# A change to a kernel

A Trainium2 kernel in raw Bass. Each change is traced through the code before it is run; then its result is given, and at the end why.

## The inputs

The reference program's inputs, by name, type and shape:

~~~text
x: float32 [64, 128, 128]
ctx_512: float32 [64, 77, 64]
L0_attn_W_in: float32 [512, 128]
L0_attn_b_in: float32 [512]
L0_attn_W_x: float32 [40, 256]
L0_attn_b_x: float32 [40]
L0_attn_W_dt: float32 [256, 8]
L0_attn_b_dt: float32 [256]
L0_attn_A_log: float32 [256, 16]
L0_attn_D: float32 [256]
L0_attn_W_out: float32 [128, 256]
L0_attn_b_out: float32 [128]
L0_xattn_ln1_g: float32 [128]
L0_xattn_ln1_b: float32 [128]
L0_xattn_ln2_g: float32 [128]
L0_xattn_ln2_b: float32 [128]
L0_xattn_a1_wq: float32 [16, 128, 32]
L0_xattn_a1_wk: float32 [16, 128, 32]
L0_xattn_a1_wv: float32 [16, 128, 32]
L0_xattn_a1_li1_w: float32 [512, 128]
L0_xattn_a1_li1_b: float32 [128]
L0_xattn_a1_lnx_g: float32 [128]
L0_xattn_a1_lnx_b: float32 [128]
L0_xattn_a1_lny_g: float32 [128]
L0_xattn_a1_lny_b: float32 [128]
L0_xattn_a1_ln3_g: float32 [128]
L0_xattn_a1_ln3_b: float32 [128]
L0_xattn_a1_li2_w: float32 [128, 512]
L0_xattn_a1_li2_b: float32 [512]
L0_xattn_a1_li3_w: float32 [512, 128]
L0_xattn_a1_li3_b: float32 [128]
L0_xattn_a2_wq: float32 [16, 128, 32]
L0_xattn_a2_wk: float32 [16, 64, 32]
L0_xattn_a2_wv: float32 [16, 64, 32]
L0_xattn_a2_li1_w: float32 [512, 128]
L0_xattn_a2_li1_b: float32 [128]
L0_xattn_a2_lnx_g: float32 [128]
L0_xattn_a2_lnx_b: float32 [128]
L0_xattn_a2_lny_g: float32 [64]
L0_xattn_a2_lny_b: float32 [64]
L0_xattn_a2_ln3_g: float32 [128]
L0_xattn_a2_ln3_b: float32 [128]
L0_xattn_a2_li2_w: float32 [128, 512]
L0_xattn_a2_li2_b: float32 [512]
L0_xattn_a2_li3_w: float32 [512, 128]
L0_xattn_a2_li3_b: float32 [128]
L0_ffn_W_r: float32 [128, 128]
L0_ffn_W_k: float32 [128, 128]
L0_ffn_W_v: float32 [128, 128]
L0_ffn_mu_r: float32 [128]
L0_ffn_mu_k: float32 [128]
L1_attn_q1_w: float32 [128, 128]
L1_attn_k1_w: float32 [128, 128]
L1_attn_k2_w: float32 [128, 128]
L1_attn_gw_w: float32 [1, 8]
L1_attn_sw_w: float32 [1, 8]
L1_attn_c_proj_w: float32 [128, 128]
L1_xattn_Wq: float32 [128, 128]
L1_xattn_bq: float32 [128]
L1_xattn_Wk: float32 [64, 128]
L1_xattn_bk: float32 [128]
L1_xattn_Wv: float32 [64, 128]
L1_xattn_bv: float32 [128]
L1_xattn_Wo: float32 [128, 128]
L1_xattn_bo: float32 [128]
L1_ffn_centroids: float32 [8, 128]
L1_ffn_gamma: float32 [8, 128]
L1_ffn_beta: float32 [8, 128]
L1_ffn_W1: float32 [8, 512, 128]
L1_ffn_b1: float32 [8, 512]
L1_ffn_W2: float32 [8, 128, 512]
L1_ffn_b2: float32 [8, 128]
~~~

## The kernel

This version passes the check below. Parts that the changes do not touch are left out, as marked.

~~~python
from contextlib import ExitStack
import numpy as np
import concourse.bass as bass
from concourse import mybir
F32 = mybir.dt.float32
BF16 = mybir.dt.bfloat16
ALU = mybir.AluOpType
ACT = mybir.ActivationFunctionType
AX = mybir.AxisListType
T = 128
C = 128
P = 128
GROUP = 4
GT = GROUP * T
EPS = 1e-5
def needed(count):
    return not (isinstance(count, int) and count <= 0)
def bcast(ap, dim, n):
    shape = list(ap.shape)
    return ap.unsqueeze(dim).broadcast_to(shape[:dim] + [n] + shape[dim:])
def by_batch(ap):
    return ap.rearrange("p (b n) -> p b n", b=GROUP)
# ... lines 23 to 27 left out
class Phase:
    def __init__(self, nc, name):
        self.nc, self.name = nc, name
    def __enter__(self):
        self.stack, self.sems = ExitStack(), []
        return self
    def sb(self, name, shape, dt=F32):
        return self.stack.enter_context(self.nc.sbuf_tensor(f"{self.name}_{name}", shape, dt))
    def bank(self, name):
        return self.stack.enter_context(self.nc.psum_tensor(f"{self.name}_{name}", [P, 512], F32))
    def sem(self, name):
        s = self.nc.alloc_semaphore(name=f"{self.name}_{name}")
        self.sems.append(s)
        return s
# ... lines 42 to 48 left out
class Weights:
    def __init__(self):
        self.at, self.n, self.parts = {}, 0, []
    def add(self, name, a):
        a = np.asarray(a)
        assert a.ndim == 2 and a.shape[0] <= P
        self.at[name] = (self.n, a.shape)
        self.parts.append(a)
        self.n += a.shape[1]
    def packed(self):
        out = np.zeros((P, self.n), np.float32)
        for (at, shape), a in zip(self.at.values(), self.parts):
            out[: shape[0], at : at + shape[1]] = a
        return out
    def view(self, tile, name):
        at, (rows, cols) = self.at[name]
        return tile[0:rows, at : at + cols]
# ... lines 66 to 69 left out
    dve.sem_inc(mark, 1)
    for b in range(GROUP):
        dve.bn_aggr(mv[:, b, :], stats[:, b, :]).then_inc(done, 1)
def inv_std(pool, power, mv, rstd, done, base):
    pool.tensor_scalar(rstd, mv[:, :, 1], EPS, None, ALU.add).then_inc(done, 1)
    pool.wait_ge(done, base + 1)
    pool.tensor_tensor(rstd, rstd, power, ALU.pow).then_inc(done, 1)
def normalise(dve, dst, src, mv, rstd):
    for b in range(GROUP):
# ... lines 79 to 111 stand in the diff
        stats = ph.sb("stats", [P, GROUP, 6])
# ... lines 113 to 156 stand in the diff
            sp.dma_start(xT[:, 0, :], env["xT"][:, 0:GT]).then_inc(xT_in[0], 16)
# ... lines 158 to 354 stand in the diff
                        o = pool.tensor_copy(parts[q:q + 32, slot, :], rest[q:q + 32, :])
                    o.then_inc(split, 1)
                    pool.wait_ge(split, at + 3)
                    pool.tensor_tensor(rest[64:96, :], rest[64:96, :], parts[64:96, slot, :], ALU.subtract)\
                        .then_inc(split, 1)
# ... lines 360 to 390 stand in the diff
    D = 32
    HD = 16 * D
    TK = T if own else env["S"]
    CK = C if own else env["CTX"]
    NT = HD // P
    N = NG * GROUP
    SCALE = float(D) ** -0.5
    with Phase(nc, name) as ph:
        wt = ph.sb("wt", [P, w.n])
        V = lambda k: w.view(wt, k)
        ident, wq, wk, wv, wo, bor, gx, bx, gy, by, sel = (V(k) for k in (
            "ident", "wq", "wk", "wv", "wo", "bor", "gx", "bx", "gy", "by", "sel"))
        bias_q, bias_k, bias_v = ph.sb("bias_q", [P, NT]), ph.sb("bias_k", [P, NT]), ph.sb("bias_v", [P, HD])
        pick = ph.sb("pick", [P, 4, P], BF16)
# ... lines 405 to 407 left out
        xT = ph.sb("xT", [P, GT])
# ... lines 409 to 428 left out
        sb = ph.bank("sums")
        pj = [ph.bank(f"proj{i}") for i in range(2)]
        (loaded, bias_mm, folded, power_set, s1_mm, max_ready, split_ready, turn_mm, nmT_ready, s2_mm, exp_ready,
         mask_ready, sum_mm, ln_ready, rinv_ready, pv_mm, oT_ready, out_mm, out_read, vec, pool_step, x1_normed,
         x1_ready, xin_ready, x1b_ready, proj_mm, by_act, by_dve, xc_ready) = (ph.sem(k) for k in (
# ... lines 434 to 437 left out
        ctx_in = [ph.sem(f"ctx_in{i}") for i in range(2)]
        mark = ph.sem("mark")
# ... lines 440 to 444 left out
        NJ = len(jobs)
        FIRST = NJ - 3 * NT
        N_ACT = sum(e == "act" for *_, e in jobs)
        N_DVE = NJ - N_ACT
        VEC = 4 * GROUP
# ... lines 450 to 463 left out
        def bank_free(n, g):
            if n >= 2:
                return emptied(n - 2, g)
            last = NJ - 1 if (NJ - 1) % 2 == n else NJ - 2
            return emptied(last, g - 1)
        def run(eng, head, step):
            head(0, 0, None, None)
            step(0, 0, range(GROUP))
            for g in range(1, NG + 1):
                step(g, g % 2, range(GROUP))
        def there(g, ahead):
            return not isinstance(g, int) or g + ahead < NG
        def lagged(g, p, lag, slot):
            n = g * GROUP + (p - lag)
            if isinstance(n, int) and not 0 <= n < N:
                return None
            return n, (g if p >= lag else g - 1), (p - lag) % GROUP, slot if p >= lag else 1 - slot
        @block.sync
        def _(sp):
            sp.dma_start(wt[:, :], wd).then_inc(loaded, 16)
            if not own:
                def fetch(g, slot):
                    if needed((g - 1) * NJ):
                        sp.wait_ge(proj_mm, (g - 1) * NJ)
                    sp.dma_start(ctx_t[0:TK, slot], env["ctx"][:, bass.ds(g * GROUP, GROUP), :]).then_inc(ctx_in[slot], 16)
# ... lines 489 to 495 left out
        def _(pe):
# ... lines 497 to 500 left out
            pe.matmul(pj[1][:, 0:HD], V("by128"), wv).then_inc(bias_mm, 1)
            pe.wait_ge(folded, FOLDED)
            def job(g, slot, n):
                what, i, _ = jobs[n]
                bank = pj[n % 2]
# ... lines 506 to 534 left out
            def first_scores(n, b, s):
                for j in range(NT):
                    for r in range(4):
                        rows = slice(32 * r, 32 * r + 32)
# ... lines 539 to 541 left out
            def second_scores(n, b, s):
                for j in range(NT):
                    for r in range(4):
                        rows = slice(32 * r, 32 * r + 32)
                        pe.matmul(sc[r][0:TK, j * T:(j + 1) * T], pick[rows, j, 0:TK], nmT[rows, b % 2, :],
                                  start=True, stop=False)
                    for r in range(4):
                        rows = slice(32 * r, 32 * r + 32)
# ... lines 550 to 615 left out
        def _(act):
# ... lines 617 to 619 left out
            def empty(g, slot, n):
# ... lines 621 to 623 left out
                bank = pj[n % 2]
# ... lines 625 to 843 left out
            def step(g, slot, rng):
                for p in rng:
                    if there(g, 1):
                        head(g + 1, 1 - slot, p)
                    if now := lagged(g, p, 4, slot):
                        n, gv, b, s = now
                        pool.wait_ge(out_read, n + 1)
                        pool.tensor_tensor(XC[:, n, :], XC[:, n, :], XB[:, n, :], ALU.add).then_inc(xc_ready, 1)
                    if own and (now := lagged(g, p, 2, slot)):
                        n, _, b, s = now
                        masked(n, b)
            run(pool, lambda g, slot, p, at: head(g, slot, p), step)
def narrow_attention_phase(nc, env, name, wd, w):
    X, NG = env["X"], env["NG"]
    TK, CK = env["S"], env["CTX"]
    D, H = 8, 16
    N = NG * GROUP
    SCALE = float(D) ** -0.5
    N_ACT = 6
    VEC = 2 * GROUP
# ... lines 864 to 866 left out
        V = lambda k: w.view(wt, k)
        ident, wq, wk, wv, wo, sel, own_head = (V(k) for k in ("ident", "wq", "wk", "wv", "wo", "sel", "own_head"))
# ... lines 869 to 871 left out
        pick = ph.sb("pick", [P, 4, P], BF16)
# ... lines 873 to 875 left out
        xT = ph.sb("xT", [P, GT])
# ... lines 877 to 894 left out
        sb = ph.bank("sums")
        pj = [ph.bank(f"proj{i}") for i in range(2)]
# ... lines 897 to 907 left out
        def run(eng, head, step):
            for what in JOBS:
                head(0, 0, what)
            step(0, 0, range(GROUP), True)
            step(1, 1, range(GROUP), True)
            for g in range(2, NG - 1):
                step(g, g % 2, range(GROUP), True)
            step(NG - 1, 1, range(GROUP), False)
            step(NG, 0, range(GROUP), False)
            step(NG + 1, 1, range(2), False)
# ... lines 918 to 921 left out
        def lagged(g, p, lag, slot):
            n = g * GROUP + (p - lag)
            if isinstance(n, int) and not 0 <= n < N:
                return None
            return n, (g if p >= lag else g - 1), (p - lag) % GROUP, slot if p >= lag else 1 - slot
# ... lines 927 to 931 left out
            def fetch(g, slot):
                if needed((g - 1) * 4):
                    sp.wait_ge(proj_mm, (g - 1) * 4)
                sp.dma_start(cT[0:CK, slot], env["ctxT"][:, bass.ds(g * (GROUP * TK), GROUP * TK)])\
                    .then_inc(ctx_in[slot], 16)
# ... lines 937 to 1099 left out
            dve.tensor_tensor(bias_o[:, :], pj[1][:, 0:C], V("bor")[:, 0:C], ALU.add).then_inc(setup, 1)
# ... lines 1101 to 1179 left out
def mlp_phase(nc, env, name, wd, w, last):
    X, XB, XC, NG = env["X"], env["XB"], env["XC"], env["NG"]
    U = 2
    with Phase(nc, name) as ph:
        wt = ph.sb("wt", [P, w.n])
        V = lambda k: w.view(wt, k)
        ident, w2, b2, w3, b3r, g3, be3 = (V(k) for k in ("ident", "w2", "b2", "w3", "b3r", "g3", "be3"))
# ... lines 1187 to 1198 left out
        yp = [ph.bank(f"yp{u}") for u in range(U)]
# ... lines 1200 to 1203 left out
        VEC = 4 * GROUP
# ... lines 1205 to 1325 left out
def channel_mix_phase(nc, env, name, wd, w):
    X, NG = env["X"], env["NG"]
    U = 2
    with Phase(nc, name) as ph:
        wt = ph.sb("wt", [P, w.n])
        V = lambda k: w.view(wt, k)
        ident, wr, wr_prev, wk, wk_prev, wv, mu_r, mu_k = (V(k) for k in (
            "ident", "wr", "wr_prev", "wk", "wk_prev", "wv", "mu_r", "mu_k"))
        xc = ph.sb("xc", [P, U, GROUP, C])
        xT = ph.sb("xT", [P, U, GROUP, T + 1])
# ... lines 1336 to 1349 left out
        VEC = 2 * GROUP + 1
# ... lines 1351 to 1452 left out
def linear_attention_phase(nc, env, name, wd, w):
    X, XC, NG = env["X"], env["XC"], env["NG"]
    H, D = 16, 8
    BIG = 40.0
    N = NG * GROUP
    BH = GROUP * H
    SETUP = 4
    VEC = 2 * GROUP
    PJ, N_ACT, N_DVE = 8, 16, 15
# ... lines 1462 to 1464 left out
        V = lambda k: w.view(wt, k)
        ident, wq, wk, wk2, gw, sw, wo, tri, tri0, up, own_head = (V(k) for k in (
            "ident", "wq", "wk", "wk2", "gw", "sw", "wo", "tri", "tri0", "up", "own_head"))
        neg = ph.sb("neg", [P, P])
        xc = ph.sb("xc", [P, GROUP, C])
        xT = ph.sb("xT", [P, GT])
# ... lines 1471 to 1497 left out
        pj = [ph.bank(f"proj{i}") for i in range(2)]
# ... lines 1499 to 1507 left out
        def run(eng, head, step):
            for half in HALVES:
                head(0, 0, half)
            step(0, 0, True)
            with eng.Fori(1, NG - 2, 2) as g:
                step(g, 1, True)
                step(g + 1, 0, True)
            step(NG - 1, 1, False)
            step(NG, 0, False)
        def lagged(g, p, lag, slot):
            n = g * GROUP + (p - lag)
            if isinstance(n, int) and not 0 <= n < N:
                return None
            return n, (g if p >= lag else g - 1), (p - lag) % GROUP, slot if p >= lag else 1 - slot
# ... lines 1522 to 1852 left out
def experts_phase(nc, env, name, wd, w, out):
    X, NG, E = env["X"], env["NG"], env["E"]
    NF = 4
    F = NF * P
    with Phase(nc, name) as ph:
        wt = ph.sb("wt", [P, w.n])
        V = lambda k: w.view(wt, k)
        ident, cen, gamma, beta, w1, b1, w2, b2, rank = (V(k) for k in (
            "ident", "cen", "gamma", "beta", "w1", "b1", "w2", "b2", "rank"))
# ... lines 1862 to 1864 left out
        xT = ph.sb("xT", [P, GT])
# ... lines 1866 to 1881 left out
        yp = [ph.bank(f"out{i}") for i in range(2)]
# ... lines 1883 to 1891 left out
        VEC = 4 * GROUP
# ... lines 1893 to 1897 left out
        D = NF - A
# ... lines 1899 to 1901 left out
        def run(head, step, tail):
            def go(eng):
                head(0, 0)
                step(0, 0, NG > 1)
                if NG > 2:
                    with eng.Fori(1, NG - 2, 2) as g:
                        step(g, 1, True)
                        step(g + 1, 0, True)
                if NG > 1:
                    step(NG - 1, 1, False)
                tail(NG - 1, 1)
            return go
# ... lines 1914 to 2007 left out
        def _(act):
# ... lines 2009 to 2029 left out
            def step(g, slot, more):
                for e in range(E):
                    i = g * E + e
                    if needed(i - 1):
                        act.wait_ge(y_mm, i - 1)
                    for j in range(NF):
                        if RELU[j] == "act":
                            act.wait_ge(hid_mm, i * NF + j + 1)
                            act.activation(hid[:, e % 2, j, :], hp[j][:, :], ACT.Relu,
                                           bias=bias1[:, e * NF + j:e * NF + j + 1]).then_inc(hid_act, 1)
                    if more:
                        head_part(g + 1, 1 - slot, e)
            run(head, step, lambda g, slot: None)(act)
        @block.vector
        def _(dve):
# ... lines 2045 to 2049 left out
            def head_part(g, slot, e):
# ... lines 2051 to 2061 left out
                if e == 3:
# ... lines 2063 to 2075 left out
                    dve.tensor_tensor(key[:, :, :], key[:, :, :], bcast(rank, 1, GROUP), ALU.mult).then_inc(gate_step, 1)
                    dve.wait_ge(gate_step, at + 3)
                    dve.tensor_reduce(kbest[:, :], key[:, :, :], AX.X, ALU.max).then_inc(gate_step, 1)
# ... lines 2079 to 2090 left out
            def add_expert(i, k, slot):
                dve.wait_ge(y_mm, i + 1)
# ... lines 2093 to 2109 left out
            def step(g, slot, more):
                for e in range(E):
                    i = g * E + e
                    if needed(i - 1):
                        dve.wait_ge(y_mm, i - 1)
# ... lines 2115 to 2136 left out
        def _(pool):
            pool.memset(power[:, :], -0.5).then_inc(power_set, 1)
            pool.wait_ge(power_set, 1)
            def head_part(g, slot, e):
                if e == 0:
                    if needed(g - 1):
                        pool.wait_ge(acc_ready, g - 1)
                    pool.tensor_copy(xc[:, slot], X[:, bass.ds(g * GROUP, GROUP), :]).then_inc(xc_ready, 1)
# ... lines 2145 to 2153 left out
            def step(g, slot, more):
                if not (isinstance(g, int) and g == 0):
                    finish(g - 1)
                if more:
                    head_part(g + 1, 1 - slot, 0)
            run(head, step, lambda g, slot: finish(g))(pool)
PHASES = ("ssm", "self", "mlp1", "cross", "mlp2", "mix", "gla", "narrow", "experts")
def decoder_kernel(nc, dram, weights, NB, S, CTX, E, out, phases=PHASES):
    ctx = ExitStack()
    with ctx:
        X, XB, XC = (ctx.enter_context(nc.sbuf_tensor(n, [P, NB, C], F32)) for n in ("X", "XB", "XC"))
        env = {"X": X, "XB": XB, "XC": XC, "NG": NB // GROUP, "S": S, "CTX": CTX, "E": E}
# ... lines 2166 to 2187 left out
        if "experts" in phases:
            experts_phase(nc, env, "experts", *W("experts"), result)
def columns(v):
    return np.ascontiguousarray(np.asarray(v).reshape(-1, P).T)
def rows(v, times=1):
    return np.tile(np.asarray(v), (P, times))
def tiles(m):
    k = m.shape[0] // P
    return np.ascontiguousarray(np.asarray(m).reshape(k, P, -1).transpose(1, 0, 2)).reshape(P, -1)
def lay_out_weights(i):
    f = {k: np.asarray(v) for k, v in i.items()}
    ident = np.eye(P, dtype=np.float32)
    at = np.arange(P)
    out = {}
    w = out["ssm"] = Weights()
    a = lambda k: f["L0_attn_" + k]
    w.add("ident", ident)
    w.add("w_in", a("W_in").T)
    w.add("b_in", columns(a("b_in")))
    R = a("W_dt").shape[1]
# ... lines 2208 to 2213 stand in the diff
    w.add("b_dt", columns(a("b_dt")))
# ... lines 2215 to 2221 stand in the diff
        a = lambda n: f["L0_xattn_" + k + n]
        flat = lambda m: m.transpose(1, 0, 2).reshape(m.shape[1], -1)
        w.add("ident", ident)
        w.add("wq", flat(a("wq")))
        w.add("wk", flat(a("wk")))
        w.add("wv", flat(a("wv")))
        w.add("wo", tiles(a("li1_w")))
        w.add("bor", rows(a("li1_b")))
        w.add("gx", a("lnx_g")[:, None])
        w.add("bx", a("lnx_b")[:, None])
        w.add("gy", a("lny_g")[:, None])
        w.add("by", a("lny_b")[:, None])
        w.add("by128", np.repeat(a("lny_b")[:, None], P, axis=1))
        w.add("sel", ((at[:, None] % 32 < 8) & (at[:, None] % 4 == np.arange(4)[None, :])).astype(np.float32))
        if kind == "self":
            w.add("g1r", rows(f["L0_xattn_ln1_g"]))
            w.add("be1r", rows(f["L0_xattn_ln1_b"]))
            w.add("mask", (at[:, None] > at[None, :]).astype(np.float32))
# ... lines 2240 to 2292 left out
    E, F, _ = a("W1").shape
# ... lines 2294 to 2314 left out
        w.parts = None
# ... lines 2316 to 2328 left out
~~~

## The check

Each version is built for the chip and then run in the instruction-level simulator with its race detector on. The run must end, and the outputs must be finite and agree with the reference within bounds. A version can fail by a data race, a semaphore race, a deadlock, NaN or inf, wrong values, a read of memory that it has not written, or a refusal by the build. The simulator fills memory that was never written with NaN and refuses most reads of bytes that still belong to an earlier tile.

## Change 1, to the kernel above

~~~diff
--- before.py
+++ after.py
@@ -79,33 +79,37 @@
         op = dve.tensor_scalar(dst(b), src(b), mv[:, b, 0:1], rstd[:, b:b + 1], ALU.subtract, ALU.mult)
     return op
 def ssm_phase(nc, env, name, wd, w):
-    X, NG = env["X"], env["NG"]
+    X, XB, XC, NG = env["X"], env["XB"], env["XC"], env["NG"]
     N = 16
-    HT = 2 * GT
-    LAGS = 6
+    U = 8
+    UNIT = 4 * GT
+    QUADS = 4 * NG
+    PJ, N_ACT, DT, SPLIT, YS = 10, 9, 4, 5, 2
+    VEC = 2 * GROUP
+    SETUP = 7
     with Phase(nc, name) as ph:
         wt = ph.sb("wt", [P, w.n])
         V = lambda k: w.view(wt, k)
-        ident, w_in, b_in, w_x, b_x, w_dt, b_dt, a_log, d_skip, w_out, bor, pick = (V(k) for k in (
-            "ident", "w_in", "b_in", "w_x", "b_x", "w_dt", "b_dt", "a_log", "d_skip", "w_out", "bor", "pick"))
+        ident, w_in, b_in, w_x, b_x, b_xB, w_dt, b_dt, a_log, d_skip, w_out, bor, pick, block32 = (V(k) for k in (
+            "ident", "w_in", "b_in", "w_x", "b_x", "b_xB", "w_dt", "b_dt", "a_log", "d_skip", "w_out", "bor", "pick",
+            "block32"))
         RX = w_x.shape[1] // 2
         xT = ph.sb("xT", [P, 2, GT])
         xi = ph.sb("xi", [P, 2, 2, GT])
         zs = ph.sb("zs", [P, 2, 2, GT])
         dbc = ph.sb("dbc", [P, GT])
+        Bt = ph.sb("Bt", [P, GROUP * N])
         rest = ph.sb("rest", [P, GT])
         parts = ph.sb("parts", [96, 2, GT], BF16)
-        spread = ph.sb("spread", [96, 32, P], BF16)
+        spread = ph.sb("spread", [96, N, P], BF16)
         dtr = ph.sb("dtr", [P, 2, GT])
         spl = ph.sb("spl", [P, 2, GT])
         delta = ph.sb("delta", [P, 2, 2, GT])
-        dx = ph.sb("dx", [P, 2, 2, GT])
+        dx = ph.sb("dx", [P, 2, GT])
+        dxT = ph.sb("dxT", [P, 2, 2, GROUP, P])
         nega = ph.sb("nega", [P, 2 * N])
-        dA = ph.sb("dA", [P, 2, HT])
-        Bs = ph.sb("Bs", [P, 2, GT])
-        dBx = ph.sb("dBx", [P, 2, HT])
-        h = ph.sb("h", [P, HT])
-        hC = ph.sb("hC", [P, 2, HT])
+        skip = ph.sb("skip", [P, 2, P])
+        dA = ph.sb("dA", [P, 2, UNIT])
         yg = ph.sb("yg", [P, 2, GT])
         xr = ph.sb("xr", [P, GROUP, C])
         r = ph.sb("r", [P, GROUP, C])
@@ -113,44 +117,48 @@
         mv = ph.sb("mv", [P, GROUP, 2])
         rstd = ph.sb("rstd", [P, GROUP])
         power = ph.sb("power", [P, GROUP])
-        bp = [ph.bank(f"b{i}") for i in range(2)]
-        cp = [ph.bank(f"c{i}") for i in range(2)]
+        db = ph.stack.enter_context(nc.psum_tensor(f"{name}_db", [P, UNIT], F32))
         yp = [ph.bank(f"y{i}") for i in range(2)]
+        cp = ph.bank("c")
         pj = ph.bank("pj")
-        op = ph.bank("op")
-        (loaded, x_in, setup, power_set, proj_mm, proj_read, dbc_ready, split, dt_ready, dx_ready,
-         spread_mm, Bs_ready, dA_ready, dBx_ready, h_ready, hC_ready, y_mm, y_step, out_mm, xr_ready, r_ready, vec,
-         pool_step, x_out) = (ph.sem(k) for k in (
-             "loaded", "x_in", "setup", "power_set", "proj_mm", "proj_read", "dbc_ready", "split",
-             "dt_ready", "dx_ready", "spread_mm", "Bs_ready", "dA_ready", "dBx_ready", "h_ready",
-             "hC_ready", "y_mm", "y_step", "out_mm", "xr_ready", "r_ready", "vec", "pool_step", "x_out"))
+        (loaded, x_in, setup, power_set, proj_mm, proj_read, Bt_ready, split, dt_ready, dx_ready, diag_ready, C_mm,
+         C_ready, dA_ready, dB_mm, h_ready, hC_dve, hC_pool, y_mm, y_step, out_mm, xr_ready, r_ready, vec, pool_step,
+         x_out) = (ph.sem(k) for k in (
+             "loaded", "x_in", "setup", "power_set", "proj_mm", "proj_read", "Bt_ready", "split", "dt_ready", "dx_ready",
+             "diag_ready", "C_mm", "C_ready", "dA_ready", "dB_mm", "h_ready", "hC_dve", "hC_pool", "y_mm", "y_step",
+             "out_mm", "xr_ready", "r_ready", "vec", "pool_step", "x_out"))
         xT_in = [ph.sem(f"xT_in{i}") for i in range(2)]
-        PJ = 7
-        DT = 4
-        SPLIT = 5
-        VEC = 2 * GROUP
-        YS = 3
-        SETUP = 4
         mark = ph.sem("mark")
         block = ph.block()
-        def lagged(g, p, lag, slot):
-            i = g * N + (p - lag)
-            if isinstance(i, int) and not 0 <= i < NG * N:
+        def diag(slot, b):
+            return XB[:, 16 * slot + 4 * b:16 * slot + 4 * b + 4, :]
+        def c_wide(q, k):
+            return XB[:, 32 + 16 * (q % 2) + 4 * k:32 + 16 * (q % 2) + 4 * k + 4, :]
+        def states(first, p):
+            return XC[:, first + 16 * (p % 2):first + 16 * (p % 2) + 16, :]
+        def of_batch(tile, b):
+            return tile[:, b * GT:(b + 1) * GT].rearrange("p (k t) -> p k t", k=4)
+        def of_state(ap, k):
+            return ap.rearrange("p (b k) t -> p b k t", k=4)[:, :, k, :]
+        def lagged(g, p, lag):
+            u = g * U + (p - lag)
+            if isinstance(u, int) and not 0 <= u < NG * U:
                 return None
-            return i, (p - lag) % N, slot if p >= lag else 1 - slot
-        def first(g):
-            return isinstance(g, int) and g == 0
-        def run(eng, head, step):
-            for p in range(N):
+            return u, (p - lag) % U, g if p >= lag else g - 1
+        def there(g):
+            return not (isinstance(g, int) and not 0 <= g < NG)
+        def run(eng, head, ahead, step):
+            for p in range(U):
                 head(0, 0, p)
-            step(0, 0, range(N), NG > 1)
-            if NG > 2:
-                with eng.Fori(1, NG - 2, 2) as g:
-                    step(g, 1, range(N), True)
-                    step(g + 1, 0, range(N), True)
-            if NG > 1:
-                step(NG - 1, 1, range(N), False)
-            step(NG, 0, range(LAGS), False)
+            ahead()
+            step(0, 0)
+            with eng.Fori(1, NG - 2, 2) as g:
+                step(g, 1)
+                step(g + 1, 0)
+            step(NG - 1, 1)
+            step(NG, 0)
+        def more(g):
+            return not (isinstance(g, int) and g >= NG - 1)
         @block.sync
         def _(sp):
             sp.dma_start(wt[:, :], wd).then_inc(loaded, 16)
@@ -158,197 +166,280 @@
             sp.dma_start(xT[:, 1, :], env["xT"][:, GT:2 * GT]).then_inc(xT_in[1], 16)
             sp.dma_start(X[:, :, :], env["x"]).then_inc(x_in, 16)
             def fetch(g, slot):
-                sp.wait_ge(proj_mm, (g - 1) * PJ - 3)
+                sp.wait_ge(proj_mm, (g - 2) * PJ + 8)
                 sp.dma_start(xT[:, slot, :], env["xT"][:, bass.ds(g * GT, GT)]).then_inc(xT_in[slot], 16)
-            if NG > 2:
-                with sp.Fori(2, NG - 1, 2) as g:
-                    fetch(g, 0)
-                    fetch(g + 1, 1)
+            with sp.Fori(2, NG - 1, 2) as g:
+                fetch(g, 0)
+                fetch(g + 1, 1)
         @block.tensor
         def _(pe):
             pe.wait_ge(loaded, 16)
             pe.wait_ge(setup, SETUP)
             def head(g, slot, p):
-                if p in (4, 5, 6):
-                    if p == 4:
-                        pe.wait_ge(xT_in[slot], 8 * (g - slot) + 16)
-                    for j in {4: (0,), 5: (1,), 6: (2, 3)}[p]:
-                        if needed(g * PJ + min(j, 2)):
-                            pe.wait_ge(proj_read, g * PJ + min(j, 2))
-                        if j == 3:
-                            if needed(g - 1):
-                                pe.wait_ge(r_ready, g - 1)
-                        pe.matmul((op if j == 3 else pj)[:, :], w_in[:, j * P:(j + 1) * P], xT[:, slot, :])\
-                            .then_inc(proj_mm, 1)
-                if p == 8:
-                    pe.wait_ge(proj_read, g * PJ + 4)
+                at = g * N_ACT
+                if p == 0:
+                    pe.wait_ge(xT_in[slot], 8 * (g - slot) + 16)
+                    for j in range(2):
+                        if needed(at + j):
+                            pe.wait_ge(proj_read, at + j)
+                        pe.matmul(pj[:, :], w_in[:, j * P:(j + 1) * P], xT[:, slot, :]).then_inc(proj_mm, 1)
+                if p == 1:
+                    pe.wait_ge(proj_read, at + 2)
                     pe.matmul(pj[0:RX, :], w_x[:, 0:RX], xi[:, slot, 0, :], start=True, stop=False)
                     pe.matmul(pj[0:RX, :], w_x[:, RX:2 * RX], xi[:, slot, 1, :], start=False, stop=True).then_inc(proj_mm, 1)
-                if p in (10, 11):
-                    j = p - 10
-                    pe.wait_ge(proj_read, g * PJ + 5 + j)
-                    pe.matmul(pj[:, :], w_dt[96:96 + 8, j * P:(j + 1) * P], dbc[96:96 + 8, :]).then_inc(proj_mm, 1)
-            def step(g, slot, rng, more):
-                for p in rng:
-                    if now := lagged(g, p, 0, slot):
-                        i, n, s = now
-                        if n == 0:
-                            pe.wait_ge(split, (g + 1) * SPLIT)
-                        if needed(i - 1):
-                            pe.wait_ge(Bs_ready, i - 1)
-                        pe.matmul(bp[n % 2][:, :], spread[:, n, :], parts[:, s, :]).then_inc(spread_mm, 1)
-                        if needed(i - 1):
-                            pe.wait_ge(hC_ready, i - 1)
-                        pe.matmul(cp[n % 2][:, :], spread[:, N + n, :], parts[:, s, :]).then_inc(spread_mm, 1)
-                    if now := lagged(g, p, 1, slot):
-                        i, n, s = now
-                        if n == 0:
-                            if needed((g if p >= 1 else g - 1) * YS):
-                                pe.wait_ge(y_step, (g if p >= 1 else g - 1) * YS)
-                        pe.wait_ge(hC_ready, i + 1)
-                        for half in range(2):
-                            mm = pe.matmul(yp[half][:, :], ident, hC[:, n % 2, half * GT:(half + 1) * GT],
-                                           start=(n == 0), stop=(n == N - 1))
+                    pe.wait_ge(proj_read, at + 3)
+                    for b in range(GROUP):
+                        for j in range(2):
+                            mm = pe.matmul(pj[:, b * N:(b + 1) * N], xi[:, slot, j, b * T:(b + 1) * T],
+                                           w_x[:, j * RX:j * RX + N], start=(j == 0), stop=(j == 1))
+                    mm.then_inc(proj_mm, 1)
+                if p == 2:
+                    pe.wait_ge(Bt_ready, g + 1)
+                    for j in range(2):
+                        pe.wait_ge(proj_read, at + 3 + j)
+                        pe.matmul(pj[:, :], w_dt[96:96 + 8, j * P:(j + 1) * P], dbc[96:96 + 8, :]).then_inc(proj_mm, 1)
+                if p == 5:
+                    for j in range(2):
+                        pe.wait_ge(proj_read, at + 5 + j)
+                        if needed(g - 1):
+                            pe.wait_ge(r_ready, g - 1)
+                        pe.matmul(pj[:, :], w_in[:, (2 + j) * P:(3 + j) * P], xT[:, slot, :]).then_inc(proj_mm, 1)
+                if p == 6:
+                    pe.wait_ge(dx_ready, g + 1)
+                    for j in range(2):
+                        pe.wait_ge(proj_read, at + 7 + j)
+                        for b in range(GROUP):
+                            mm = pe.transpose(pj[:, b * T:(b + 1) * T], dx[:, j, b * T:(b + 1) * T], ident)
+                        mm.then_inc(proj_mm, 1)
+            def c_spread(g, slot, nq, k):
+                n = g * N + 4 * nq + k
+                if needed(n):
+                    pe.wait_ge(C_ready, n)
+                if nq == 0 and k == 0:
+                    pe.wait_ge(split, (g + 1) * SPLIT)
+                pe.matmul(cp[:, :], spread[:, 4 * nq + k, :], parts[:, slot, :]).then_inc(C_mm, 1)
+            def ahead():
+                for k in range(4):
+                    c_spread(0, 0, 0, k)
+            def c_next(g, slot, p, i):
+                nq, k = p // 2 + 1, 2 * (p % 2) + i
+                if nq < 4:
+                    c_spread(g, slot, nq, k)
+                elif more(g):
+                    c_spread(g + 1, 1 - slot, 0, k)
+            def step(g, slot):
+                for p in range(U):
+                    if there(g):
+                        u, nq, half = g * U + p, p // 2, p % 2
+                        if p == 0:
+                            pe.wait_ge(proj_read, (g + 1) * N_ACT)
+                            pe.wait_ge(diag_ready, (g + 1) * GROUP)
+                        if needed(u):
+                            pe.wait_ge(h_ready, u)
+                        for turn in range(GROUP):
+                            for i in range(4):
+                                b, rows = (i + turn) % GROUP, slice(32 * i, 32 * i + 32)
+                                mm = pe.matmul(of_batch(db, b)[:, :, 32 * i:32 * i + 32], dxT[rows, slot, half, b, :],
+                                               diag(slot, b)[rows, nq, :].rearrange("p (k t) -> p k t", k=4))
+                        mm.then_inc(dB_mm, 1)
+                        c_next(g, slot, p, 0)
+                    if now := lagged(g, p, 2):
+                        u, at, gy = now
+                        nq, half = at // 2, at % 2
+                        if nq == 0:
+                            if needed(gy * YS):
+                                pe.wait_ge(y_step, (gy - 1) * YS + half + 1)
+                            pe.matmul(yp[half][:, :], skip[:, half, :], xi[:, slot if p >= 2 else 1 - slot, half, :],
+                                      start=True, stop=False)
+                        pe.wait_ge(hC_dve, u + 1)
+                        pe.wait_ge(hC_pool, u + 1)
+                        for k in range(4):
+                            mm = pe.matmul(yp[half][:, :].rearrange("p (b t) -> p b t", b=GROUP), ident,
+                                           of_state(states(32, at), k), start=False, stop=(nq == 3 and k == 3))
                         mm.then_inc(y_mm, 1)
-                    if p == 2 and not first(g):
+                    if there(g):
+                        c_next(g, slot, p, 1)
+                    if p == 4 and there(g - 1):
                         pe.wait_ge(y_step, g * YS)
+                        if more(g) and there(g):
+                            pe.wait_ge(proj_read, (g + 1) * N_ACT + 5)
                         for b in range(GROUP):
                             for half in range(2):
-                                mm = pe.matmul(op[:, b * C:(b + 1) * C], yg[:, half, b * T:(b + 1) * T],
+                                mm = pe.matmul(pj[:, b * C:(b + 1) * C], yg[:, half, b * T:(b + 1) * T],
                                                w_out[:, half * C:(half + 1) * C], start=(half == 0), stop=(half == 1))
                         mm.then_inc(out_mm, 1)
-                    if more:
+                    if there(g) and more(g):
                         head(g + 1, 1 - slot, p)
-            run(pe, head, step)
+            run(pe, head, ahead, step)
         @block.scalar
         def _(act):
+            act.preload_act_table_set("natural_log_exp_and_others")
             act.wait_ge(loaded, 16)
             act.activation(nega[:, :], a_log, ACT.Exp).then_inc(setup, 1)
+            act.wait_ge(setup, SETUP)
             def head(g, slot, p):
                 at = g * PJ
-                if p in (4, 5):
-                    j = p - 4
-                    act.wait_ge(proj_mm, at + j + 1)
-                    if needed((g - 1) * YS):
-                        act.wait_ge(y_step, (g - 1) * YS)
-                    act.activation(xi[:, slot, j, :], pj[:, :], ACT.Identity, bias=b_in[:, j:j + 1])\
-                        .then_inc(proj_read, 1)
-                if p == 6:
+                if p == 0:
                     for j in range(2):
-                        act.wait_ge(proj_mm, at + 3 + j)
-                        act.activation(zs[:, slot, j, :], (op if j else pj)[:, :], ACT.Silu, bias=b_in[:, 2 + j:3 + j])\
-                            .then_inc(proj_read, 1)
-                if p == 8:
-                    act.wait_ge(proj_mm, at + 5)
+                        act.wait_ge(proj_mm, at + j + 1)
+                        if needed((g - 2) * U + 2 + j):
+                            act.wait_ge(y_mm, (g - 2) * U + 2 + j)
+                        act.activation(xi[:, slot, j, :], pj[:, :], ACT.Identity, bias=b_in[:, j:j + 1]).then_inc(proj_read, 1)
+                if p == 1:
+                    act.wait_ge(proj_mm, at + 3)
                     if needed(g * SPLIT):
                         act.wait_ge(split, g * SPLIT)
                     act.activation(dbc[0:RX, :], pj[0:RX, :], ACT.Identity, bias=b_x[0:RX, :]).then_inc(proj_read, 1)
-                if p in (10, 11):
-                    j = p - 10
-                    act.wait_ge(proj_mm, at + 6 + j)
-                    if needed(g * DT):
-                        act.wait_ge(dt_ready, g * DT)
-                    act.activation(dtr[:, j, :], pj[:, :], ACT.Identity, bias=b_dt[:, j:j + 1]).then_inc(proj_read, 1)
-                if p == 12:
-                    act.wait_ge(proj_read, at + 7)
+                if p == 2:
+                    for j in range(2):
+                        act.wait_ge(proj_mm, at + 5 + j)
+                        if needed(g * DT):
+                            act.wait_ge(dt_ready, g * DT)
+                        act.activation(dtr[:, j, :], pj[:, :], ACT.Identity, bias=b_dt[:, j:j + 1]).then_inc(proj_read, 1)
+                if p == 3:
+                    act.wait_ge(proj_read, g * N_ACT + 5)
                     act.activation(spl[:, :, :], dtr[:, :, :], ACT.Abs).then_inc(dt_ready, 1)
                     act.wait_ge(dt_ready, g * DT + 1)
                     act.activation(spl[:, :, :], spl[:, :, :], ACT.Exp, scale=-1.0).then_inc(dt_ready, 1)
                     act.wait_ge(dt_ready, g * DT + 2)
                     act.activation(spl[:, :, :], spl[:, :, :], ACT.Ln, bias=1.0).then_inc(dt_ready, 1)
-            def step(g, slot, rng, more):
-                for p in rng:
-                    if now := lagged(g, p, 0, slot):
-                        i, n, s = now
-                        act.wait_ge(spread_mm, 2 * i + 1)
-                        if needed(i - 1):
-                            act.wait_ge(dBx_ready, i - 1)
-                        act.activation(Bs[:, n % 2, :], bp[n % 2][:, :], ACT.Copy).then_inc(Bs_ready, 1)
-                        if n == 0:
-                            act.wait_ge(dt_ready, (g + 1) * DT)
-                        if needed(i - 1):
-                            act.wait_ge(h_ready, i - 1)
-                        for half in range(2):
-                            o = act.activation(
-                                dA[:, n % 2, half * GT:(half + 1) * GT].rearrange("p (b t) -> p b t", b=GROUP)[:, :, 1:T],
-                                by_batch(delta[:, s, half, :])[:, :, 1:T], ACT.Exp,
-                                scale=nega[:, half * N + n:half * N + n + 1])
-                        o.then_inc(dA_ready, 1)
-                    if more:
+                if p == 5:
+                    for j in range(2):
+                        act.wait_ge(proj_mm, at + 7 + j)
+                        if needed((g - 1) * YS):
+                            act.wait_ge(y_step, (g - 1) * YS)
+                        act.activation(zs[:, slot, j, :], pj[:, :], ACT.Silu, bias=b_in[:, 2 + j:3 + j]).then_inc(proj_read, 1)
+                    act.preload_act_table_set("natural_log_exp_and_others")
+                if p == 6:
+                    for j in range(2):
+                        act.wait_ge(proj_mm, at + 9 + j)
+                        if needed((g - 1) * U):
+                            act.wait_ge(dB_mm, (g - 1) * U)
+                        act.activation(dxT[:, slot, j, :, :], pj[:, :].rearrange("p (b d) -> p b d", b=GROUP), ACT.Identity)\
+                            .then_inc(proj_read, 1)
+            def decay(g, slot, p):
+                u, nq, half = g * U + p, p // 2, p % 2
+                if p == 0:
+                    act.wait_ge(dt_ready, (g + 1) * DT)
+                if needed(u - 1):
+                    act.wait_ge(h_ready, u - 1)
+                for k in range(4):
+                    n = half * N + 4 * nq + k
+                    o = act.activation(dA[:, p % 2, :].rearrange("p (b k t) -> p b k t", b=GROUP, k=4)[:, :, k, 1:T],
+                                       by_batch(delta[:, slot, half, :])[:, :, 1:T], ACT.Exp, scale=nega[:, n:n + 1])
+                o.then_inc(dA_ready, 1)
+            def c_copy(g, nq, k):
+                n = g * N + 4 * nq + k
+                act.wait_ge(C_mm, n + 1)
+                last = 2 * (4 * g + nq) - 2
+                if needed(last):
+                    act.wait_ge(hC_pool, last)
+                    act.wait_ge(hC_dve, last)
+                act.activation(c_wide(nq, k), by_batch(cp[:, :]), ACT.Copy).then_inc(C_ready, 1)
+            def ahead():
+                decay(0, 0, 0)
+                for k in range(4):
+                    c_copy(0, 0, k)
+            def c_next(g, p, i):
+                nq, k = p // 2 + 1, 2 * (p % 2) + i
+                if nq < 4:
+                    c_copy(g, nq, k)
+                elif more(g):
+                    c_copy(g + 1, 0, k)
+            def step(g, slot):
+                if not there(g):
+                    return
+                for p in range(U):
+                    if p < U - 1:
+                        decay(g, slot, p + 1)
+                    elif more(g):
+                        decay(g + 1, 1 - slot, 0)
+                    c_next(g, p, 0)
+                    if more(g):
                         head(g + 1, 1 - slot, p)
-            act.wait_ge(setup, SETUP)
-            run(act, head, step)
+                    c_next(g, p, 1)
+            run(act, head, ahead, step)
         @block.vector
         def _(dve):
+            dve.memset(dA[:, :, :], 0.0).then_inc(setup, 1)
             dve.wait_ge(loaded, 16)
-            dve.tensor_copy(spread[:, :, :], bcast(pick, 2, P)).then_inc(setup, 1)
-            dve.memset(dA[:, :, :], 0.0).then_inc(setup, 1)
-            dve.wait_ge(setup, 3)
+            dve.tensor_copy(spread[:, :, :], bcast(pick[:, N:2 * N], 2, P)).then_inc(setup, 1)
+            for j in range(2):
+                dve.tensor_scalar(skip[:, j, :], ident, d_skip[:, j:j + 1], None, ALU.mult).then_inc(setup, 1)
+            dve.memset(Bt[:, :], 0.0).then_inc(setup, 1)
+            dve.wait_ge(setup, 6)
             dve.tensor_scalar(nega[:, :], nega[:, :], -1.0, None, ALU.mult).then_inc(setup, 1)
             dve.wait_ge(setup, SETUP)
             def head(g, slot, p):
-                if p == 13:
+                if p == 1:
+                    dve.wait_ge(proj_mm, g * PJ + 4)
+                    if needed(g * GROUP):
+                        dve.wait_ge(diag_ready, g * GROUP)
+                    dve.tensor_tensor(Bt[:, :], pj[:, 0:GROUP * N], b_xB, ALU.add).then_inc(Bt_ready, 1)
+                if p == 4:
                     dve.wait_ge(dt_ready, g * DT + 3)
+                    if needed((g - 1) * U - 1):
+                        dve.wait_ge(dA_ready, (g - 1) * U)
                     dve.scalar_tensor_tensor(delta[:, slot].rearrange("p a t -> p (a t)"),
                                              dtr[:, :, :].rearrange("p a t -> p (a t)"), 0.0,
                                              spl[:, :, :].rearrange("p a t -> p (a t)"), ALU.max, ALU.add)\
                         .then_inc(dt_ready, 1)
-            def step(g, slot, rng, more):
-                for p in rng:
-                    if p == 1 and not first(g):
-                        dve.wait_ge(y_mm, g * N)
-                        for half in range(2):
-                            o = dve.scalar_tensor_tensor(yg[:, half, :], xi[:, 1 - slot, half, :], d_skip[:, half:half + 1],
-                                                         yp[half][:, :], ALU.mult, ALU.add)
-                            o.then_inc(y_step, 1)
-                        dve.wait_ge(y_step, g * YS - 1)
-                        dve.tensor_tensor(yg[:, :, :], yg[:, :, :], zs[:, 1 - slot], ALU.mult).then_inc(y_step, 1)
-                    if now := lagged(g, p, 0, slot):
-                        i, n, s = now
-                        dve.wait_ge(dA_ready, i + 1)
-                        dve.wait_ge(dBx_ready, i + 1)
-                        if needed(i):
-                            dve.wait_ge(hC_ready, i)
-                        dve.tensor_tensor_scan(h[:, :], dA[:, n % 2, :], dBx[:, n % 2, :], 0.0, ALU.mult, ALU.add)\
-                            .then_inc(h_ready, 1)
-                        dve.wait_ge(h_ready, i + 1)
-                        dve.wait_ge(spread_mm, 2 * i + 2)
-                        if needed(i - 1):
-                            dve.wait_ge(y_mm, i - 1)
-                        dve.tensor_tensor(hC[:, n % 2, :].rearrange("p (a t) -> p a t", a=2),
-                                          h[:, :].rearrange("p (a t) -> p a t", a=2),
-                                          bcast(cp[n % 2][:, :], 1, 2), ALU.mult).then_inc(hC_ready, 1)
-                    if p == 3 and not first(g):
+            def step(g, slot):
+                for p in range(U):
+                    if there(g):
+                        u, nq, half = g * U + p, p // 2, p % 2
+                        dve.wait_ge(dB_mm, u + 1)
+                        dve.wait_ge(dA_ready, u + 1)
+                        if needed(u - 1):
+                            dve.wait_ge(hC_pool, u - 1)
+                        dve.tensor_tensor_scan(states(0, p).rearrange("p m t -> p (m t)"), dA[:, p % 2, :], db[:, :], 0.0,
+                                               ALU.mult, ALU.add).then_inc(h_ready, 1)
+                        dve.wait_ge(h_ready, u + 1)
+                        dve.wait_ge(C_ready, g * N + 4 * nq + 4)
+                        if needed(u - 1):
+                            dve.wait_ge(y_mm, u - 1)
+                        dve.tensor_tensor(of_state(states(32, p), 3), of_state(states(0, p), 3), c_wide(nq, 3), ALU.mult)\
+                            .then_inc(hC_dve, 1)
+                    if p in (1, 2) and there(g - 1):
+                        half = p - 1
+                        dve.wait_ge(y_mm, g * U - 1 + half)
+                        if needed(g - 1):
+                            dve.wait_ge(out_mm, g - 1)
+                        dve.tensor_tensor(yg[:, half, :], yp[half][:, :], zs[:, 1 - slot, half, :], ALU.mult)\
+                            .then_inc(y_step, 1)
+                    if p == 5 and there(g - 1):
                         dve.wait_ge(out_mm, g)
                         dve.wait_ge(xr_ready, g)
-                        dve.tensor_tensor(r[:, :, :], by_batch(op[:, :]), xr[:, :, :], ALU.add).then_inc(r_ready, 1)
+                        dve.tensor_tensor(r[:, :, :], by_batch(pj[:, :]), xr[:, :, :], ALU.add).then_inc(r_ready, 1)
                         dve.wait_ge(r_ready, g)
                         row_stats(dve, lambda b: r[:, b, :], stats[:, :, :], mv[:, :, :], vec, (g - 1) * VEC, mark)
-                    if p == 4 and not first(g):
+                    if p == 7 and there(g - 1):
                         dve.wait_ge(pool_step, g * 2)
                         normalise(dve, lambda b: X[:, (g - 1) * GROUP + b, :], lambda b: r[:, b, :], mv[:, :, :], rstd[:, :])\
                             .then_inc(x_out, 1)
-                    if more:
+                    if there(g) and more(g):
                         head(g + 1, 1 - slot, p)
-            run(dve, head, step)
+            run(dve, head, lambda: None, step)
         @block.gpsimd
         def _(pool):
             pool.memset(power[:, :], -0.5).then_inc(power_set, 1)
             pool.wait_ge(power_set, 1)
             pool.wait_ge(x_in, 16)
             pool.wait_ge(loaded, 16)
+            pool.wait_ge(setup, SETUP)
             def head(g, slot, p):
                 at = g * SPLIT
-                if p == 9:
-                    pool.wait_ge(proj_read, g * PJ + 5)
-                    if needed((g - 1) * 2 * N):
-                        pool.wait_ge(spread_mm, (g - 1) * 2 * N)
+                if p == 1:
+                    pool.wait_ge(proj_read, g * N_ACT + 3)
+                    if needed((g - 1) * N):
+                        pool.wait_ge(C_mm, (g - 1) * N)
                     pool.sem_inc(mark, 1)
                     pool.tensor_copy(parts[:, slot, :], dbc[0:96, :]).then_inc(split, 1)
                     pool.wait_ge(split, at + 1)
                     for q in (32, 64):
                         o = pool.tensor_tensor(rest[q:q + 32, :], dbc[q:q + 32, :], parts[q:q + 32, slot, :], ALU.subtract)
                     o.then_inc(split, 1)
+                if p == 2:
                     pool.wait_ge(split, at + 2)
                     pool.sem_inc(mark, 1)
                     for q in (32, 64):
@@ -360,31 +451,45 @@
                     pool.wait_ge(split, at + 4)
                     pool.sem_inc(mark, 1)
                     pool.tensor_copy(parts[64:96, slot, :], rest[64:96, :]).then_inc(split, 1)
-                    pool.wait_ge(split, at + 5)
-                if p == 14:
+                if p in (3, 4):
+                    pool.wait_ge(split, at + SPLIT)
+                    pool.wait_ge(Bt_ready, g + 1)
+                    if needed((g - 1) * U):
+                        pool.wait_ge(dB_mm, (g - 1) * U)
+                    for b in ((0, 1) if p == 3 else (2, 3)):
+                        pool.tensor_tensor(diag(slot, b).rearrange("p q (k t) -> p (q k) t", k=4),
+                                           bcast(Bt[:, b * N:(b + 1) * N], 2, 32), bcast(block32, 1, N), ALU.mult)\
+                            .then_inc(diag_ready, 1)
+                if p == 5:
                     pool.wait_ge(dt_ready, (g + 1) * DT)
-                    pool.tensor_tensor(dx[:, slot], delta[:, slot], xi[:, slot], ALU.mult).then_inc(dx_ready, 1)
-            def step(g, slot, rng, more):
-                for p in rng:
-                    if now := lagged(g, p, 0, slot):
-                        i, n, s = now
-                        if n == 0:
-                            pool.wait_ge(dx_ready, g + 1)
-                        pool.wait_ge(Bs_ready, i + 1)
-                        if needed(i - 1):
-                            pool.wait_ge(h_ready, i - 1)
-                        pool.tensor_tensor(dBx[:, n % 2, :].rearrange("p (a t) -> p a t", a=2), dx[:, s],
-                                           bcast(Bs[:, n % 2, :], 1, 2), ALU.mult).then_inc(dBx_ready, 1)
-                    if p == 1 and not first(g):
-                        pool.tensor_tensor(xr[:, :, :], X[:, bass.ds((g - 1) * GROUP, GROUP), :], by_batch(bor), ALU.add)\
-                            .then_inc(xr_ready, 1)
-                    if p == 3 and not first(g):
+                    if needed(g * PJ):
+                        pool.wait_ge(proj_mm, g * PJ)
+                    pool.tensor_tensor(dx[:, :, :], delta[:, slot], xi[:, slot], ALU.mult).then_inc(dx_ready, 1)
+            def step(g, slot):
+                for p in range(U):
+                    if there(g):
+                        u, nq = g * U + p, p // 2
+                        if p in (2, 3) and more(g):
+                            pool.wait_ge(split, (g + 1) * SPLIT + (2 if p == 2 else SPLIT))
+                        pool.wait_ge(h_ready, u + 1)
+                        pool.wait_ge(C_ready, g * N + 4 * nq + 4)
+                        if needed(u - 1):
+                            pool.wait_ge(y_mm, u - 1)
+                        pool.tensor_tensor(
+                            states(32, p).rearrange("p (b k) t -> p b k t", k=4)[:, :, 0:3, :],
+                            states(0, p).rearrange("p (b k) t -> p b k t", k=4)[:, :, 0:3, :],
+                            XB[:, 32 + 16 * (nq % 2):48 + 16 * (nq % 2), :].rearrange("p (k b) t -> p b k t", k=4)[:, :, 0:3, :],
+                            ALU.mult).then_inc(hC_pool, 1)
+                    if p == 3 and there(g - 1):
+                        pool.tensor_tensor(xr[:, :, :], X[:, bass.ds((g - 1) * GROUP, GROUP), :], bcast(bor, 1, GROUP),
+                                           ALU.add).then_inc(xr_ready, 1)
+                    if p == 6 and there(g - 1):
                         pool.wait_ge(vec, g * VEC)
                         pool.sem_inc(mark, 1)
                         inv_std(pool, power[:, :], mv[:, :, :], rstd[:, :], pool_step, (g - 1) * 2)
-                    if more:
+                    if there(g) and more(g):
                         head(g + 1, 1 - slot, p)
-            run(pool, head, step)
+            run(pool, head, lambda: None, step)
 def wide_attention_phase(nc, env, name, wd, w, kind):
     X, XB, XC, NG = env["X"], env["XB"], env["XC"], env["NG"]
     own = kind == "self"
@@ -2208,6 +2313,7 @@
     order = np.concatenate([np.arange(R, R + 32)] * 3 + [np.arange(R)])
     w.add("w_x", tiles(a("W_x")[order].T))
     w.add("b_x", a("b_x")[order][:, None])
+    w.add("b_xB", rows(a("b_x")[R:R + 16], GROUP))
     w_dt = np.zeros((P, a("W_dt").shape[0]), np.float32)
     w_dt[96:96 + R] = a("W_dt").T
     w.add("w_dt", w_dt)
@@ -2215,7 +2321,8 @@
     w.add("a_log", tiles(a("A_log")))
     w.add("d_skip", columns(a("D")))
     w.add("w_out", tiles(a("W_out").T))
-    w.add("bor", rows(a("b_out"), GROUP))
+    w.add("bor", rows(a("b_out")))
+    w.add("block32", (at[:, None] % 32 == np.arange(32)[None, :]).astype(np.float32))
     w.add("pick", (at[:96, None] % 32 == np.arange(32)[None, :]).astype(np.float32))
     for kind, k in (("self", "a1_"), ("cross", "a2_")):
         w = out[kind] = Weights()
~~~

### Trace

1. Hunks in order. Constants: U=8, UNIT=2048, PJ=10, N_ACT=9, DT=4, SPLIT=5, YS=2, VEC=8, SETUP=7. Buffers: Bt, dxT, skip and a larger dA come in; Bs, dBx, h and hC go; XB carries diag (maps 0-31) and c_wide (32-63); XC carries states. PSUM: db, yp x2, cp, pj. New semaphores: Bt_ready, diag_ready, C_mm, C_ready, dB_mm, hC_dve, hC_pool. Helpers and run: 8 units a group. SP: fetch threshold. PE, ACT, DVE, Pool: rewritten. Weights: b_xB, block32, bor narrowed to C columns.

2. Space. PSUM: db takes 2048 fp32 = 4 banks, yp 2, cp 1, pj 1, which is exactly 8. SBUF for the phase: wt is 1657 columns (6.6 KB) if R=8, dA 16 KB, the rest about 69 KB, total near 92 KB. XB[32+16+16] needs NB of at least 64; at 64 the three residents take 96 KiB, together about 190 KB, under 208 KiB. NB itself is not printed.

3. Setup. ACT's nega gives 1; DVE gives dA, spread, two skips and Bt, 5; `wait_ge(setup, 6)` needs all six, and the scaling makes 7. dA column t=0 stays zero because decay writes only 1:T, so the scan restarts at each of its 16 rows.

4. The pj sequence. Writes per group: xi 2, RX 3, Bt 4, dt 6, z 8, transposes 10. ACT waits +1,+2; +3; +5,+6; +7,+8; +9,+10: matched. Reads by ACT: xi 2, dbc 3, dtr 5, zs 7, dxT 9. PE waits +2 before RX, +3 before Bt, Bt_ready before dt0, +4 before dt1, +5/+6 before z, +7/+8 before the transposes, and `(g+1) * N_ACT` before group g uses dxT. Each write follows the read before it.

5. Does the output projection trample pj? At p==4 of step g it waits proj_read (g+1)*9+5, the second dtr read. z follows at p==5 behind r_ready, with head's g-1 equal to the step's g, which DVE raises in its own p==5. At step NG-1 the guard is absent, but PE waited NG*9 at p==0. At step NG, y_step NG*2 comes from DVE after r of step NG-1. Closed.

6. The bits in pj. In Bt each b runs start then stop before the next b starts, so a later clear harms no open group. The output projection has the same shape. yp opens with the full-bank skip matmul, start=True, then sixteen accumulating matmuls; no other start hits that bank meanwhile.

7. dB arithmetic. dxT[t', d] times diag[t', (k,t)], where diag holds Bt[t', n] where t'%32 equals t, over rows 32i..32i+31 into columns 32i..32i+31. That yields dx[d,t]*B[t,n]. b_xB takes b_x[R:R+16], and w_x's first 16 columns are the same rows. pick[:, N:2N] selects C, and spread index 4*nq+k agrees. Layout (b k t) is common to db, dA and states; c_wide is (k b t), and both readers index it so.

8. Row tiles in db. Turn 0 sends i=0..3 to banks 0..3; turn 1 sends i=0 to bank 1, which row tile 1 wrote three matmuls earlier. The Trainium skill (PSUM page) says different row tiles may not write one bank at the same time. Is overlap possible? Row tile 0 must finish its own turn 0 first, and starts are about 4 ns apart, so the margin is slim. Rotation keeps simultaneous four apart, but no wait separates the turns. This stays open as the main risk; nothing printed shows that the check models streaming overlap inside one queue.

9. db reuse: PE waits h_ready u, so scan u-1 has read it; DVE waits dB_mm u+1. dA: decay u waits h_ready u-1, scan u-2 done. XC 32-63: hC u waits y_mm u-1, so y of u-2 is done, on both DVE and Pool.

10. States 0-31: scan u overwrites what hC u-2 read. Pool is covered by hC_pool u-1. The removed `wait_ge(hC_ready, i)` covered DVE's own read; now scan u-1 was issued behind that read on a strict FIFO, and DVE waited h_ready u for it before hC u-1. The read sits ahead of an instruction whose completion was waited for.

11. c_wide: quad q waits for 2q-2 on both hC counts, the end of quad q-2. cp: C_spread n waits C_ready n. parts[slot] waits C_mm (g-1)*16, all of group g-2.

12. Slots at g=2: xi waits y_mm 2 and 3, past the skip matmuls of units 0 and 1 of group 0. delta waits dA_ready 8. diag and dxT wait dB_mm 8. zs waits y_step 2. dx waits proj_mm 20. Bt waits diag_ready 8. fetch(2) waits proj_mm 8, the last z, and PE waits xT_in 32. All match.

13. Tail of a group. yg half 0 waits y_mm 8g-1 (unit 6), half 1 waits 8g. PE's skip at p=2,3 waits (gy-1)*2+half+1, which DVE raises at p=1,2; DVE's yg there needs PE's p=0,1 y.

14. Can they block? At p=5: PE issues dB, C, y of unit 3, C, then z waiting for r. DVE needs dB 5, decay 5 (ACT's p=4), C quad 2 (p=2,3), out_mm from p=4, xr from Pool's p=3. None sits behind z. ACT's second copy follows its head, yet PE issued that C matmul before its own head. At p=6 PE waits dx_ready, from Pool's p=5 after DVE's delta at p=4. At p=7 ACT's decay of the next group waits dt_ready and h_ready 8g+7, both earlier. Pool's split waits: +2 is met by head p=1, +5 by head p=2. The prologue runs in the same order.

15. Operands: the scan reads one PSUM tensor and one SBUF tensor; Pool touches only SBUF; the transposes are fp32 to fp32; yg takes yp and zs, one from PSUM. natural_log_exp is reloaded after Silu.

16. Weighing: counts, slots and order all close. The riskiest new access is the rotated row-tile write to db, followed by states 0-31, which the h_ready wait closes. The forecast is a pass, with a bank conflict as the leading alternative.

Verdict before the run: it passes the check (chance of passing: 75 in 100).

### Result

The version failed with a data race.

~~~text
PsumBankConflict: PSUM bank conflict (core 0): PE WRITE(ssm_db) and the earlier PE WRITE(ssm_db) both use PSUM bank 1, partitions 0-31, and nothing orders them: the earlier instruction is PE instruction #30 and engine PE is only synchronized with PE instructions through #27. PSUM collision: two Tensor Engine matmuls from different row tiles (stationary operands at SBUF partitions 32 and 0, tiling mode 32x128) write the same PSUM bank quadrant (partitions 0-127 and 0-127) without ordering. The PE array runs different row tiles of one tiling mode concurrently; on trn2 this is NRT error 1004 (PSUM_COLLISION) at 4 or more fp32 columns per matmul and silently wrong sums at 1-2 columns.
Prior Instruction I-140 :  PE Matmult out=[dt.float32@ssm_db_set+544:[[2048, 128], [128, 4], [1, 32]]] in=[dt.float32@XB_set+262656:[[8192, 32], [1, 128]], dt.float32@ssm_dxT_set+65664:[[2048, 32], [1, 128]]] start_tensor_calc=True stop_tensor_calc=True tile_size=(32, 128) tile_position=(32, 0) 
Current Instruction I-143 :  PE Matmult out=[dt.float32@ssm_db_set+512:[[2048, 128], [128, 4], [1, 32]]] in=[dt.float32@XB_set+512:[[8192, 32], [1, 128]], dt.float32@ssm_dxT_set+128:[[2048, 32], [1, 128]]] start_tensor_calc=True stop_tensor_calc=True tile_size=(32, 128) tile_position=(0, 0) 
~~~

## Trying a fix

Step 8 already found this fault and left it open. PE #30 (I-140) is turn 0, i=1, `b`=1, at ssm_db+544; I-143 is turn 1, i=0, `b`=1, at +512. Both hit bank 1, with PE synchronized only through #27. Each later turn needs a completion wait on the preceding turn.

~~~diff
--- before.py
+++ after.py
@@ -130,4 +130,5 @@
         xT_in = [ph.sem(f"xT_in{i}") for i in range(2)]
         mark = ph.sem("mark")
+        turn_mm = ph.sem("turn_mm")
         block = ph.block()
         def diag(slot, b):
@@ -238,8 +239,12 @@
                             pe.wait_ge(h_ready, u)
                         for turn in range(GROUP):
+                            if turn:
+                                pe.wait_ge(turn_mm, u * 3 + turn)
                             for i in range(4):
                                 b, rows = (i + turn) % GROUP, slice(32 * i, 32 * i + 32)
                                 mm = pe.matmul(of_batch(db, b)[:, :, 32 * i:32 * i + 32], dxT[rows, slot, half, b, :],
                                                diag(slot, b)[rows, nq, :].rearrange("p (k t) -> p k t", k=4))
+                            if turn < GROUP - 1:
+                                mm.then_inc(turn_mm, 1)
                         mm.then_inc(dB_mm, 1)
                         c_next(g, slot, p, 0)
~~~

Turns 0 to 2 each raise `turn_mm` on their last matmul, so unit `u` starts at 3u and the waits ask for 3u+1 to 3u+3. Matmuls complete in order, and the existing `h_ready` wait separates units. The wait follows its own increment on PE, so it cannot block. One semaphore is added and no memory. The remaining risk is a second fault, in the new WAR orders or the numerics, that the early stop hid. Chance of passing: 77 in 100.

The patched version failed with a data race.

~~~text
RaceCondition: Serialization hazard (Pool instruction with Q7 core 2 reading SBUF partitions 32-47 then Pool instruction with Q7 core 0 reading SBUF partitions 32-47): the earlier instruction is Pool instruction #24 and engine Pool is only synchronized with Pool instructions through #23 when the current instruction issues; two Q7 cores both reading, or both writing, the same 16 SBUF partitions at the same time can corrupt data and hang the Pool engine (seen on trn2 hardware). Make the Pool engine wait for the earlier instruction's completion before it issues the current one.
Earlier instruction:
I-2930 :  PL TensorTensor wait:S[ssm_y_mm]>=1 out=[dt.float32@XC_set+4096:[[8192, 128], [512, 4], [1, 384]]] in=[dt.float32@XC_set:[[8192, 128], [512, 4], [1, 384]], dt.float32@XB_set+6144:[[8192, 128], [128, 4], [512, 3], [1, 128]]] op=AluOpType.mult  update:S[ssm_hC_pool]++1
Current instruction:
[cut]
~~~

### A second try, on top of the first

The run shows that the bank conflict is gone and a second fault that it hid now appears. Pool #24 (I-2930) is hC of unit 2: it waits for `y_mm` 1, starts at partition 0, and core 2 reads partitions 32-47. The current instruction is cut. Right after that hC at p=2 comes `head(g + 1, 1 - slot, p)`, whose `for q in (32, 64)` operations start at partition 32, so core 0 reads 32-47. Its `wait_ge(split, at + 2)` names #23, issued before the hC, so it covers nothing of #24. The change set this off by putting hC before the second split stage. The repair needs a wait for `hC_pool` u+1 between them. At p=1 `split` at+1 follows the hC; the waits at p=2 and p=3 guard the opposite direction.

~~~diff
--- before.py
+++ after.py
@@ -486,4 +486,6 @@
                             XB[:, 32 + 16 * (nq % 2):48 + 16 * (nq % 2), :].rearrange("p (k b) t -> p b k t", k=4)[:, :, 0:3, :],
                             ALU.mult).then_inc(hC_pool, 1)
+                        if p == 2 and more(g):
+                            pool.wait_ge(hC_pool, u + 1)
                     if p == 3 and there(g - 1):
                         pool.tensor_tensor(xr[:, :, :], X[:, bass.ds((g - 1) * GROUP, GROUP), :], bcast(bor, 1, GROUP),
~~~

Pool raises `hC_pool` once per unit, so u+1 names exactly the hC just issued, and a wait behind its own increment cannot block. The shifted-partition work in `head` at p=2 then starts with every Pool instruction before it finished. The prologue runs no hC and needs nothing. No count or space changes. What remains is a later fault, perhaps in the final groups or the numerics, which neither run has reached. Chance of passing: 77 in 100.

The patched version passed the check.

The run bears out both waits: each fault leaves once its wait is in; the patched version was not run on a chip. The patch cures both. The PE waits name each turn's last matmul, more than one bank needs, and give up overlap between turns of one unit; the Pool wait gives up core overlap at p=2. The second cause says the "`for q in (32, 64)` operations start at partition 32"; the second starts at 64.

## Why change 1 failed

The deciding rule is in the first message and in the Trainium skill's PSUM page: different row tiles may not write one bank and quadrant at once, and software must order them. Queue order on PE does not do that. Before the change, the printed matmuls of this phase that contract over at most 32 rows all read `w_dt[96:96 + 8, ...]`, one row tile, so no such pair arose.

A chip is exposed too. The skill reports error 1004 for such writes at four or more fp32 columns, and each matmul here writes 128. How often this schedule would overlap is not run.

The second fault has its own rule. In a Pool compute instruction the cores are counted from the operand's start partition, so a shift of the start hands the same 16 partitions to another core, and program order does not hold the cores apart. Before the change the whole split ran inside `p == 9`: it opened with a copy from partition 0 whose completion was awaited, and it ended with `pool.wait_ge(split, at + 5)`.

The trace in hindsight. Step 8 reached the first pair exactly: "turn 1 sends i=0 to bank 1, which row tile 1 wrote three matmuls earlier". It also noted that "no wait separates the turns". It then leaned on row tile 0 having to finish its own turn 0 first, and on nothing printed showing that the check models overlap inside one queue.

The first point orders row tile 0 only against itself. It does not order it against row tile 1, which by the quoted spacing starts about 4 ns later and so can still be writing. The second point treats a missing description of the checker as evidence, although the PSUM page assigns this ordering to software.

Step 16 compounds the slip by saying that "counts, slots and order all close" after step 8 was left open.

The Pool fault was reached by no step. Step 14 matched the split waits at +2 and +5 as counts, and step 15 asked only whether Pool stays in SBUF. Listing Pool's instructions in issue order with their start partitions would have shown a full-width product directly in front of a copy that starts at 32.

To carry over. When matmuls whose short operands start at different partitions are packed together, list row tile and PSUM bank for every one, across loop turns. Any bank and quadrant reached by two row tiles of one tiling mode needs a completion wait or an explicit drain between them, or a layout that ties each bank to one row tile. Do the same for Pool: when two compute instructions start at different partitions and share some, look for a wait on the earlier one's completion before the later one issues.
